# A change to a kernel

A Trainium2 kernel in raw Bass. Each change is traced through the code before it is run; then its result is given, and at the end why.

## The inputs

From the reference program:

~~~python
kernel_name = 'mk_flamingo_gated_d1_seqx_r4_53f67a'
~~~

The reference program's inputs, by name, type and shape:

~~~text
x: float32 [4, 512, 512]
itok_BxS_13_99985: int32 [4, 512]
ctx_2048: float32 [4, 512, 512]
g_xattn: float32 [1]
g_ffn: float32 [1]
L0_ffn_Wr: float32 [512, 8]
L0_ffn_br: float32 [8]
L0_ffn_Wd: float32 [8, 512, 16]
L0_ffn_bd: float32 [8, 16]
L0_ffn_Wu: float32 [8, 16, 512]
L0_ffn_bu: float32 [8, 512]
~~~

## The kernel

This version passes the check below. Parts that the changes do not touch are left out, as marked.

~~~python
import numpy as np
import concourse.bass as bass
from concourse import mybir
from contextlib import ExitStack
def kernel_body(
    nc: bass.Bass,
    x: bass.AP,
    tok: bass.AP,
    ctx_w: bass.AP,
    g_xattn: bass.AP,
    g_ffn: bass.AP,
    Wr: bass.AP,
    br: bass.AP,
    Wd: bass.AP,
    bd: bass.AP,
    Wu: bass.AP,
    bu: bass.AP,
    out: bass.AP,
):
    fp32, fp16 = mybir.dt.float32, mybir.dt.float16
    i32, u32 = mybir.dt.int32, mybir.dt.uint32
    ALU = mybir.AluOpType
    ACT = mybir.ActivationFunctionType
    AX = mybir.AxisListType
    P = 128
    B, S, D = x.shape
    N = B * S
    E = ctx_w.shape[0]
    KC = D // P
    C = N // P
    T = N // P + E - 1
    VOCAB = 25000
    PER_EXPERT = VOCAB // E
    EF, _, R = Wd.shape
    ER = EF * R
    HC = ER + EF
    BONUS = 3.0 * (1.0 - min(1 / 1250, 1.0))
    EPS = 1e-5
    SKIP = 2 * N
    WK = 10
    PK = 15
    SB = 127 + 63 + WK
    ONE_EXP = float(1 << 23)
# ... lines 44 to 46 left out
    with ctx:
        def sb(name, shape, dt=fp32):
            return ctx.enter_context(nc.sbuf_tensor(name, shape, dt))
        def pb(name, shape, dt=fp32):
            return ctx.enter_context(nc.psum_tensor(name, shape, dt))
        def sem(name):
            return ctx.enter_context(nc.semaphore(name))
        ident = sb("ident", [P, P])
        before = sb("before", [P, P])
        ones = sb("ones", [P, P])
# ... lines 57 to 89 left out
        expert_i = sb("expert_i", [P, T], i32)
# ... lines 91 to 93 left out
        sq_act = sb("sq_act", [P, D])
        sq_dve = sb("sq_dve", [P, D])
        row_sq = sb("row_sq", [P, E, KC])
        part_sq = sb("part_sq", [P, E])
        top_sq = sb("top_sq", [1, E])
        top_all = sb("top_all", [P, E])
        half_exp = sb("half_exp", [P, E], i32)
        half_exp_f = sb("half_exp_f", [P, E])
        scale_w = sb("scale_w", [P, E], i32)
# ... lines 103 to 112 left out
        gates_in = sb("gates_in", [P, 2])
        gates = sb("gates", [P, 2])
        wd_nat = sb("wd_nat", [P, EF, KC, R])
        wr_nat = sb("wr_nat", [P, KC, EF])
        w_in_hi = sb("w_in_hi", [P, KC, HC], fp16)
        w_in_lo = sb("w_in_lo", [P, KC, HC], fp16)
        b_in = sb("b_in", [P, HC])
        b_s = sb("b_s", [P, HC])
        wu_nat = sb("wu_nat", [ER, D])
        wu_hi = sb("wu_hi", [ER, D], fp16)
        wu_lo = sb("wu_lo", [ER, D], fp16)
        Q = 32
        Q3 = 3 * Q
        bu_nat = sb("bu_nat", [Q3, D])
# ... lines 127 to 146 left out
        neg_half = sb("neg_half", [P, 1])
        h = sb("h", [P, D])
        hT_hi = sb("hT_hi", [P, KC, P], fp16)
        hT_lo = sb("hT_lo", [P, KC, P], fp16)
        silu = sb("silu", [P, D])
        prod = sb("prod", [P, D])
        pT_hi = sb("pT_hi", [P, KC, P], fp16)
        pT_lo = sb("pT_lo", [P, KC, P], fp16)
# ... lines 155 to 175 left out
        ps_a = pb("ps_a", [P, D])
        ps_pT = pb("ps_pT", [P, KC, P])
        ps_y = pb("ps_y", [P, D])
        ps_h2T = pb("ps_h2T", [P, KC, P])
# ... lines 180 to 184 left out
        s_small = sem("s_small")
        s_gather = [sem(f"s_gather{t}") for t in range(T)]
        s_scatter = sem("s_scatter")
        s_const = sem("s_const")
        s_pool = sem("s_pool")
# ... lines 190 to 196 left out
        s_sq = sem("s_sq")
        s_partsq = sem("s_partsq")
        s_sqT = sem("s_sqT")
        s_topsq = sem("s_topsq")
        s_topall = sem("s_topall")
        s_scale = sem("s_scale")
# ... lines 203 to 206 left out
        s_wlo = sem("s_wlo")
# ... lines 208 to 222 left out
        a_done = sem("a_done")
# ... lines 224 to 227 left out
        pT_lo_done = sem("pT_lo_done")
        y_done = sem("y_done")
        x1_done = sem("x1_done")
        stats2 = sem("stats2")
# ... lines 232 to 256 left out
        FIRST, LAST = -3, T + 3
        def some(k):
            return 0 <= k < T
        def pipeline(eng, step, first):
            for i in range(first, FULL0):
                step(i, some)
            with eng.Fori(FULL0, FULL1) as i:
                step(i, lambda k: True)
            for i in range(FULL1, LAST):
                step(i, some)
        def col(k):
            return bass.ds(k, 1)
        def wait_last(eng, done, k):
            if not (isinstance(k, int) and k == 0):
                eng.wait_ge(done, k)
        AHEAD = 4
        w_banks = [ps_wT, ps_pT, ps_y, ps_o]
        ACT_SQ = [KC] + [KC - 1] * (E - 1)
        act_sq_until = [sum(ACT_SQ[:e + 1]) for e in range(E)]
        @block.sync
        def _(sp):
            sp.dma_start(tok_i[:, :], tok.rearrange("b (q c) -> (b q) c", c=C)).then_inc(s_tok, 16)
            for e in range(E):
                sp.dma_start(w_nat[:, e, :, :], ctx_w[e, :, :].rearrange("(c p) k -> p c k", p=P))\
                  .then_inc(s_wload[e], 16)
            for t in range(T):
                sp.wait_ge(s_gather[t], 16)
                sp.sem_inc(x_in, 1)
            sp.wait_ge(s_scatter, 16 * T)
        @block.gpsimd
        def _(pool):
            g = nc.gpsimd
            g.memset(ident[:, :], 0.0).then_inc(s_pool, 1)
            g.memset(before[:, :], 1.0).then_inc(s_pool, 1)
            g.memset(ones[:, :], 1.0)
            g.memset(neg_half[:, :], -0.5)
            g.iota(count_edge[:, :], pattern=[[P, C]], base=0, channel_multiplier=0,
                   allow_small_or_imprecise_dtypes=True)
            pool.wait_ge(s_pool, 2)
            g.affine_select(out=ident[:, :], in_=ident[:, :], compare_op=ALU.not_equal, fill=1.0,
                            base=0, pattern=[[-1, P]], channel_multiplier=1)
            g.affine_select(out=before[:, :], in_=before[:, :], compare_op=ALU.is_gt, fill=0.0,
                            base=0, pattern=[[1, P]], channel_multiplier=-1)
            g.iota(row_id1[:, :], pattern=[[1, C]], base=1, channel_multiplier=C,
                   allow_small_or_imprecise_dtypes=True)
            g.iota(tile_no[:, :], pattern=[[1, T]], base=0, channel_multiplier=0,
                   allow_small_or_imprecise_dtypes=True)
            g.iota(slot_no[:, :], pattern=[[1, P]], base=0, channel_multiplier=0,
                   allow_small_or_imprecise_dtypes=True).then_inc(s_const, 1)
            g.memset(bu_nat[:, :], 0.0)
            g.memset(w_rep[:, :, :], 0.0)
            g.memset(sq_parts[:, :], 0.0).then_inc(s_const, 1)
            pool.wait_ge(s_gather_rows, 1)
            def gather(t):
                if t < T:
                    g.indirect_dma_start(
                        out=xs[:, t, :], out_offset=None, in_=x_rows[:, :],
                        in_offset=bass.IndirectOffsetOnAxis(ap=gather_rows[:, t:t + 1], axis=0),
                    ).then_inc(s_gather[t], 16)
            for t in range(AHEAD):
                gather(t)
            steps = [0]
            def then(ins):
                steps[0] += 1
                ins.then_inc(rs_step, 1)
                pool.wait_ge(rs_step, steps[0])
            def rstd(n, mv, k, done):
                then(g.tensor_scalar(ve[:, n, k:k + 1], mv[:, 1:2], EPS, None, ALU.add))
                then(g.tensor_tensor(rs[:, n, k:k + 1], ve[:, n, k:k + 1], neg_half[:, :], ALU.pow))
                g.tensor_scalar(mrs[:, n, k:k + 1], mv[:, 0:1], -1.0, rs[:, n, k:k + 1],
                                ALU.mult, ALU.mult).then_inc(done, 1)
            for i in range(FIRST, LAST):
                if 0 <= i + 3 < T:
                    pool.wait_ge(aggr1, i + 4)
                    rstd(0, mv1, i + 3, rstd1)
                gather(i + 3 + AHEAD)
                if 0 <= i - 1 < T:
                    pool.wait_ge(aggr2, i)
                    rstd(1, mv2, i - 1, rstd2)
                if i == 0:
                    pool.wait_ge(s_scatter_rows, 1)
                if 0 <= i - 3 < T:
                    pool.wait_ge(out_done, i - 2)
                    g.indirect_dma_start(
                        out=out_rows[:, :],
                        out_offset=bass.IndirectOffsetOnAxis(ap=scatter_rows[:, i - 3:i - 2], axis=0),
                        in_=xs[:, i - 3, :], in_offset=None,
                        bounds_check=N - 1, oob_is_err=False,
                    ).then_inc(s_scatter, 16)
        @block.tensor
        def _(pe):
            mm, tr = nc.tensor.matmul, nc.tensor.transpose
            def w_blocks(e):
                pe.wait_ge(s_wload[e], 16)
                for kc in range(KC):
                    if e:
                        pe.wait_ge(s_wlo, (e - 1) * KC + kc + 1)
                    for c in range(KC):
                        last = tr(w_banks[kc][:, c, :] if len(w_banks[kc].shape) == 3
                                  else w_banks[kc][:, c * P:(c + 1) * P],
                                  w_nat[:, e, c, kc * P:(kc + 1) * P], ident[:, :])
                    last.then_inc(s_wT, 1)
            def top_norms(pair):
                pe.wait_ge(s_partsq, pair + 1)
                for n in range(2):
                    last = tr(ps_h2T[0:1, n, :], part_sq[:, 2 * pair + n:2 * pair + n + 1], ident[:, :])
                last.then_inc(s_sqT, 1)
                pe.wait_ge(s_topsq, pair + 1)
                mm(ps_h2T[:, 2 + pair, 0:2], ones[0:1, :], top_sq[:, 2 * pair:2 * pair + 2],
                   start=True, stop=True).then_inc(s_topall, 1)
            pe.wait_ge(s_const, 1)
            pe.wait_ge(s_counts, 1)
            mm(ps_hid[:, 0:E], before[:, :], per_row[:, :], start=True, stop=True)
            mm(ps_hid[:, E:2 * E], ones[:, :], per_row[:, :], start=True, stop=True).then_inc(s_rows_mm, 1)
            w_blocks(0)
            pe.wait_ge(s_hot, 1)
            for c in range(C):
                last = mm(ps_hT[:, 0, 0:T], hot_slot[:, c, :], hot_tile[:, c, :],
                          start=(c == 0), stop=(c == C - 1))
            last.then_inc(s_rows_mm, 1)
            top_norms(0)
            w_blocks(1)
            top_norms(1)
            w_blocks(2)
            def split_product(ps, lhs_hi, lhs_lo, e):
                for kc in range(KC):
                    hi = w_hi[:, bass.ds(e, 1), kc, :].rearrange("p e n -> p (e n)")
                    lo = w_lo[:, bass.ds(e, 1), kc, :].rearrange("p e n -> p (e n)")
                    mm(ps[:, :], lhs_hi[:, kc, :], hi, start=(kc == 0), stop=False)
                    mm(ps[:, :], lhs_hi[:, kc, :], lo, start=False, stop=False)
                    last = mm(ps[:, :], lhs_lo[:, kc, :], hi, start=False, stop=(kc == KC - 1))
                return last
            def step(i, has):
                if has(i - 1):
                    k = i - 1
                    pe.wait_ge(prod_done, k + 1)
                    for c in range(KC):
                        last = tr(ps_pT[:, c, :], prod[:, c * P:(c + 1) * P], ident[:, :])
                    last.then_inc(pT_done, 1)
                if has(i):
                    k = i
                    e = pe.value_load(expert_i[0:1, col(k)], min_val=0, max_val=E - 1)
                    if isinstance(k, int) and k == 0:
                        pe.wait_ge(s_wlo, (e + 1) * KC)
                    pe.wait_ge(hT_lo_done, k + 1)
                    split_product(ps_a, hT_hi, hT_lo, e).then_inc(a_done, 1)
                if has(i + 1):
                    k = i + 1
                    pe.wait_ge(normed1, k + 1)
                    for c in range(KC):
                        last = tr(ps_hT[:, c, :], h[:, c * P:(c + 1) * P], ident[:, :])
                    last.then_inc(hT_done, 1)
                if has(i - 2):
                    k = i - 2
                    pe.wait_ge(normed2, k + 1)
                    for c in range(KC):
                        last = tr(ps_h2T[:, c, :], h2[:, c, :], ident[:, :])
                    last.then_inc(h2T_done, 1)
                if has(i - 3):
                    k = i - 3
                    pe.wait_ge(weighted_done, k + 1)
                    wait_last(pe, wtT_lo_done, k)
                    tr(ps_wT[:, 0, :], weighted[:, :], ident[:, :])
                    tr(ps_wT[0:Q3, 1, :], w_rep[:, :, :].rearrange("p a q -> p (a q)"),
                       ident[:, :]).then_inc(wtT_done, 1)
                if has(i - 1):
                    k = i - 1
                    e = pe.value_load(expert_i[0:1, col(k)], min_val=0, max_val=E - 1)
                    pe.wait_ge(pT_lo_done, k + 1)
                    wait_last(pe, x1_done, k)
                    split_product(ps_y, pT_hi, pT_lo, e).then_inc(y_done, 1)
                if has(i - 2):
                    k = i - 2
                    pe.wait_ge(h2T_lo_done, k + 1)
                    wait_last(pe, hid_done, k)
                    for c in range(KC):
                        mm(ps_hid[:, 0:HC], h2T_hi[:, c, :], w_in_hi[:, c, :], start=(c == 0), stop=False)
                        mm(ps_hid[:, 0:HC], h2T_hi[:, c, :], w_in_lo[:, c, :], start=False, stop=False)
                        last = mm(ps_hid[:, 0:HC], h2T_lo[:, c, :], w_in_hi[:, c, :],
                                  start=False, stop=(c == KC - 1))
                    last.then_inc(hid_mm, 1)
                if has(i - 3):
                    k = i - 3
                    pe.wait_ge(wtT_lo_done, k + 1)
                    wait_last(pe, out_done, k)
                    mm(ps_o[:, :], wtT_hi[:, :], wu_hi[:, :], start=True, stop=False)
                    mm(ps_o[:, :], wtT_hi[:, :], wu_lo[:, :], start=False, stop=False)
                    mm(ps_o[:, :], wtT_lo[:, :], wu_hi[:, :], start=False, stop=False)
                    mm(ps_o[:, :], gwT[:, :], bu3[:, :], start=False, stop=True).then_inc(o_mm, 1)
            step(-1, some)
            w_blocks(3)
            pe.wait_ge(s_expert, 1)
            step(0, some)
            pe.wait_ge(s_wlo, E * KC)
            pe.wait_ge(s_ffn_part, 1)
            mm(ps_hid[:, 0:2], ones[:, :], ffn_parts[:, :], start=True, stop=True).then_inc(s_ffn_tot, 1)
            step(1, some)
            pe.wait_ge(s_ffn_w, 1)
            pipeline(pe, step, 2)
        @block.scalar
        def _(act):
            a = nc.scalar.activation
            act.dma_start(gates_in[:, 0:1], g_xattn.rearrange("(a n) -> a n", a=1).to_broadcast([P, 1])).then_inc(s_small, 16)
            act.dma_start(gates_in[:, 1:2], g_ffn.rearrange("(a n) -> a n", a=1).to_broadcast([P, 1])).then_inc(s_small, 16)
            act.dma_start(b_in[:, 0:ER], bd.rearrange("(a e) r -> a (e r)", a=1).to_broadcast([P, ER])).then_inc(s_small, 16)
            act.dma_start(b_in[:, ER:HC], br.rearrange("(a e) -> a e", a=1).to_broadcast([P, EF])).then_inc(s_small, 16)
            act.dma_start(wr_nat[:, :, :], Wr.rearrange("(p c) e -> p c e", c=KC)).then_inc(s_small, 16)
            act.dma_start(wd_nat[:, :, :, :], Wd.rearrange("e (p c) r -> p e (c r)", c=KC)).then_inc(s_small, 16)
            act.dma_start(wu_nat[:, :], Wu.rearrange("e r d -> (e r) d")).then_inc(s_small, 16)
            act.wait_ge(s_const, 2)
            for n in range(3):
                act.dma_start(bu_nat[n * Q:n * Q + EF, :], bu[:, :]).then_inc(s_small, 16)
            def square_sums(e):
                act.wait_ge(s_wload[e], 16)
                for c in range(ACT_SQ[e]):
                    n = 1 + (act_sq_until[e - 1] if e else 0) + c
                    act.wait_ge(s_sq, n)
                    a(sq_act[:, :], w_nat[:, e, c, :], ACT.Square,
                      accum_out=row_sq[:, e, c:c + 1]).then_inc(s_sq, 1)
            def high_parts(e):
                act.wait_ge(s_scale, e // 2 + 1)
                for kc in range(KC):
                    act.wait_ge(s_wT, e * KC + kc + 1)
                    bank = w_banks[kc]
                    ps = bank[:, :, :].rearrange("p c q -> p (c q)") if len(bank.shape) == 3 else bank[:, :]
                    a(w_hi[:, e, kc, :], ps, ACT.Copy, scale=s_w[:, e:e + 1]).then_inc(s_whi, 1)
            def ffn_squares():
                act.wait_ge(s_small, 16 * 10)
                act.wait_ge(s_sq, 1 + act_sq_until[-1])
                parts = [(wd_nat[:, :, :, :], sq_act[:, :].rearrange("p (e c r) -> p e c r", c=KC, r=R), P),
                         (wr_nat[:, :, :], sq_act[:, 0:KC * EF].rearrange("p (c e) -> p c e", e=EF), P),
                         (b_in[0:1, :], sq_act[0:1, 0:HC], 1),
                         (wu_nat[:, :], sq_act[:, :], ER),
                         (bu_nat[0:EF, :], sq_act[0:EF, :], EF)]
                act.wait_ge(s_ffn_scale, 1)
                for n, (src, dst, rows) in enumerate(parts):
                    if n:
                        act.wait_ge(s_ffn_sq, n)
                    a(dst, src, ACT.Square, accum_out=sq_parts[0:rows, n:n + 1]).then_inc(s_ffn_sq, 1)
            def ffn_high_parts():
                act.wait_ge(s_ffn_scale, 2)
                a(w_in_hi[:, :, 0:ER].rearrange("p c (e r) -> p e c r", r=R), wd_nat[:, :, :, :],
                  ACT.Copy, scale=s_ffn[:, 0:1])
                a(w_in_hi[:, :, ER:HC], wr_nat[:, :, :], ACT.Copy, scale=s_ffn[:, 0:1])
                a(wu_hi[:, :], wu_nat[:, :], ACT.Copy, scale=s_ffn[:, 1:2])
                a(bu3[:, :], bu_nat[:, :], ACT.Copy, scale=s_ffn[0:Q3, 1:2]).then_inc(s_ffn_hi, 1)
            def step(i, has):
                if has(i - 1):
                    k = i - 1
                    act.wait_ge(pT_done, k + 1)
                    wait_last(act, y_done, k)
                    a(pT_hi[:, :, :], ps_pT[:, :, :], ACT.Copy).then_inc(pT_hi_done, 1)
                if has(i - 3):
                    k = i - 3
                    act.wait_ge(gap_done, k + 1)
                    a(half_tanh[:, :], gap[:, :], ACT.Tanh, scale=half_inv[:, :]).then_inc(tanh_done, 1)
                if has(i - 2):
                    k = i - 2
                    act.wait_ge(rstd2, k + 1)
                    wait_last(act, h2T_done, k)
                    a(h2[:, :, :], xs[:, col(k), :].rearrange("p o (q c) -> p c (o q)", c=KC),
                      ACT.Identity, bias=mrs[:, 1, col(k)], scale=rs[:, 1, col(k)]).then_inc(normed2, 1)
                if has(i):
                    k = i
                    act.wait_ge(a_done, k + 1)
                    a(silu[:, :], ps_a[:, :], ACT.Silu, scale=inv_t[:, col(k)]).then_inc(silu_done, 1)
                if has(i + 1):
                    k = i + 1
                    act.wait_ge(hT_done, k + 1)
                    wait_last(act, a_done, k)
                    a(hT_hi[:, :, :], ps_hT[:, :, :], ACT.Copy).then_inc(hT_hi_done, 1)
                if has(i - 2):
                    k = i - 2
                    act.wait_ge(h2T_done, k + 1)
                    wait_last(act, hid_mm, k)
                    a(h2T_hi[:, :, :], ps_h2T[:, :, :], ACT.Copy).then_inc(h2T_hi_done, 1)
                if has(i - 3):
                    k = i - 3
                    act.wait_ge(wtT_done, k + 1)
                    wait_last(act, o_mm, k)
                    a(wtT_hi[:, :], ps_wT[:, 0, :], ACT.Copy)
                    a(gwT[:, :], ps_wT[0:Q3, 1, :], ACT.Copy).then_inc(wtT_hi_done, 1)
                if has(i + 2):
                    k = i + 2
                    act.wait_ge(rstd1, k + 1)
                    wait_last(act, hT_done, k)
                    a(h[:, :], xs[:, col(k), :].rearrange("p o d -> p (o d)"), ACT.Identity,
                      bias=mrs[:, 0, col(k)], scale=rs[:, 0, col(k)]).then_inc(normed1, 1)
            act.wait_ge(s_const, 1)
            a(sq_act[0:1, 0:1], ident[0:1, 0:1], ACT.Silu).then_inc(s_sq, 1)
            act.wait_ge(s_sq, 1)
            square_sums(0)
            square_sums(1)
            square_sums(2)
            high_parts(0)
            square_sums(3)
            high_parts(1)
            act.wait_ge(s_small, 16 * 10)
            a(gates[:, :], gates_in[:, :], ACT.Tanh).then_inc(s_gates, 1)
            step(-2, some)
            high_parts(2)
            step(-1, some)
# ... lines 559 to 565 left out
        def _(dve):
            v = nc.vector
            steps = [0]
            def then(ins):
                steps[0] += 1
                ins.then_inc(s_route, 1)
                dve.wait_ge(s_route, steps[0])
# ... lines 573 to 577 left out
            for e in range(1, E):
                last = v.tensor_scalar(ge[:, e, :], tok_i[:, :], float(e * PER_EXPERT), None, ALU.is_ge)
            then(last)
            then(v.tensor_tensor(member[:, :, :], ge[:, 0:E, :], ge[:, 1:E + 1, :], ALU.subtract))
            v.reduce_sum(per_row[:, :], member[:, :, :], axis=AX.X).then_inc(s_counts, 1)
            then(v.tensor_tensor_scan(run[:, :], member[:, :, :].rearrange("p e c -> p (e c)"),
                                      zeros[:, :], 0.0, ALU.add, ALU.add))
            then(v.tensor_copy(prev_end[:, 1:E],
                               run[:, :].rearrange("p (e c) -> p e c", c=C)[:, 0:E - 1, C - 1]))
            dve.wait_ge(s_const, 1)
            dve.wait_ge(s_rows_mm, 1)
            then(v.tensor_tensor(over[:, :, :], ps_hid[:, E:2 * E].unsqueeze(2).to_broadcast([P, E, C]),
                                 count_edge[:, :].unsqueeze(1).to_broadcast([P, E, C]), ALU.is_gt))
            then(v.reduce_sum(tiles_of[:, :], over[:, :, :], axis=AX.X))
            then(v.tensor_tensor_scan(tile_end[:, :], tiles_of[:, :], zeros[:, 0:E], 0.0,
                                      ALU.add, ALU.add))
# ... lines 594 to 597 left out
            then(v.tensor_tensor(cand[:, :, :], run[:, :].rearrange("p (e c) -> p e c", c=C),
                                 shift[:, :].unsqueeze(2).to_broadcast([P, E, C]), ALU.add))
            then(v.tensor_tensor(cand[:, :, :], cand[:, :, :], member[:, :, :], ALU.mult))
            then(v.reduce_sum(slot1[:, :], cand[:, :, :].rearrange("p e c -> p c e"), axis=AX.X))
            then(v.tensor_copy(slot_i[:, :], slot1[:, :]))
            v.tensor_scalar(tile_i[:, :], slot_i[:, :], 7, None, ALU.logical_shift_right)
            then(v.tensor_scalar(in_tile_i[:, :], slot_i[:, :], P - 1, None, ALU.bitwise_and))
            v.tensor_copy(tile_f[:, :], tile_i[:, :])
            then(v.tensor_copy(in_tile_f[:, :], in_tile_i[:, :]))
            then(v.tensor_tensor(is_tile[:, :, :], tile_f[:, :].unsqueeze(2).to_broadcast([P, C, T]),
                                 tile_no[:, :].unsqueeze(1).to_broadcast([P, C, T]), ALU.is_equal))
            v.tensor_tensor(hot_tile[:, :, :], is_tile[:, :, :],
                            row_id1[:, :].unsqueeze(2).to_broadcast([P, C, T]), ALU.mult)
            v.tensor_tensor(hot_slot[:, :, :], in_tile_f[:, :].unsqueeze(2).to_broadcast([P, C, P]),
                            slot_no[:, :].unsqueeze(1).to_broadcast([P, C, P]),
                            ALU.is_equal).then_inc(s_hot, 1)
            def square_sums(e):
                dve.wait_ge(s_wload[e], 16)
                for c in range(ACT_SQ[e], KC):
                    then(v.tensor_tensor_reduce(
                        out=sq_dve[:, :], in0=w_nat[:, e, c, :], in1=w_nat[:, e, c, :], scale=1.0,
                        scalar=0.0, op0=ALU.mult, op1=ALU.add, accum_out=row_sq[:, e, c:c + 1]))
            def top_rows(pair):
                dve.wait_ge(s_sq, 1 + act_sq_until[2 * pair + 1])
                v.reduce_max(part_sq[:, 2 * pair:2 * pair + 2], row_sq[:, 2 * pair:2 * pair + 2, :],
                             axis=AX.X).then_inc(s_partsq, 1)
            def scales(pair):
                two = slice(2 * pair, 2 * pair + 2)
                dve.wait_ge(s_sqT, pair + 1)
                v.reduce_max(top_sq[:, two], ps_h2T[0:1, 0:2, :], axis=AX.X).then_inc(s_topsq, 1)
                dve.wait_ge(s_topall, pair + 1)
                then(v.tensor_copy(top_all[:, two], ps_h2T[:, 2 + pair, 0:2]))
                then(v.tensor_scalar(half_exp[:, two], top_all[:, two].bitcast(i32), 24, None,
                                     ALU.logical_shift_right))
                v.tensor_scalar(scale_w[:, two], half_exp[:, two], -ONE_EXP, SB * ONE_EXP,
                                ALU.mult, ALU.add).then_inc(s_scale, 1)
            def low_parts(e):
                for kc in range(KC):
                    dve.wait_ge(s_whi, e * KC + kc + 1)
                    bank = w_banks[kc]
                    ps = bank[:, :, :].rearrange("p c q -> p (c q)") if len(bank.shape) == 3 else bank[:, :]
                    v.scalar_tensor_tensor(w_lo[:, e, kc, :], ps, s_w[:, e:e + 1], w_hi[:, e, kc, :],
                                           ALU.mult, ALU.subtract).then_inc(s_wlo, 1)
            def row_numbers():
                dve.wait_ge(s_rows_mm, 2)
                then(v.tensor_copy(row1[:, :], ps_hT[:, 0, 0:T]))
                v.tensor_scalar(gather_rows[:, :], row1[:, :], -1.0, 0.0, ALU.add, ALU.max)\
                 .then_inc(s_gather_rows, 1)
                then(v.tensor_scalar(pad[:, :], row1[:, :], 0.0, float(SKIP), ALU.is_equal, ALU.mult))
                then(v.tensor_tensor(scatter_f[:, :], row1[:, :], pad[:, :], ALU.add))
                v.tensor_scalar(scatter_rows[:, :], scatter_f[:, :], -1.0, None, ALU.add)\
                 .then_inc(s_scatter_rows, 1)
            def experts():
                for e in range(E - 1):
                    last = v.tensor_scalar(past[:, e, :], tile_no[:, :], tile_end[:, e:e + 1], None, ALU.is_ge)
                then(last)
                then(v.reduce_sum(expert_f[:, :], past[:, :, :].rearrange("p e t -> p t e"), axis=AX.X))
                v.tensor_copy(expert_i[:, :], expert_f[:, :]).then_inc(s_expert, 1)
            def tables():
                then(v.tensor_copy(half_exp_f[:, :], half_exp[:, :]))
                for e in range(E):
                    last = v.tensor_scalar(exp_of[:, e, :], expert_f[:, :], float(e),
                                           half_exp_f[:, e:e + 1], ALU.is_equal, ALU.mult)
                then(last)
                then(v.reduce_sum(exp_t[:, :], exp_of[:, :, :].rearrange("p e t -> p t e"), axis=AX.X))
                v.tensor_scalar(prod_bits[:, :], exp_t[:, :], -ONE_EXP, (SB - PK) * ONE_EXP,
                                ALU.mult, ALU.add)
                then(v.tensor_scalar(inv_bits[:, :], exp_t[:, :], ONE_EXP, (254 - SB) * ONE_EXP,
                                     ALU.mult, ALU.add))
                then(v.tensor_tensor(inv2[:, :], inv_t, inv_t, ALU.mult))
                then(v.tensor_tensor(inv3[:, :], inv2[:, :], inv_t, ALU.mult))
                dve.wait_ge(s_gates, 1)
                v.tensor_scalar(b_in[:, ER:HC], b_in[:, ER:HC], BONUS, None, ALU.add).then_inc(s_ffn_scale, 1)
                v.tensor_scalar(y_t[:, :], inv3[:, :], gates[:, 0:1], 2.0 ** PK, ALU.mult,
                                ALU.mult).then_inc(s_tables, 1)
            def ffn_scales():
                dve.wait_ge(s_ffn_sq, 5)
                then(v.reduce_sum(ffn_parts[:, 0:1], sq_parts[:, 0:3], axis=AX.X))
                then(v.tensor_scalar(ffn_parts[0:1, 0:1], ffn_parts[0:1, 0:1], 1.0, None, ALU.add))
                v.reduce_sum(ffn_parts[:, 1:2], sq_parts[:, 3:5], axis=AX.X).then_inc(s_ffn_part, 1)
                dve.wait_ge(s_ffn_tot, 1)
                then(v.tensor_copy(ffn_tot[:, :], ps_hid[:, 0:2]))
                then(v.tensor_scalar(ffn_half[:, :], ffn_tot[:, :].bitcast(i32), 24, None,
                                     ALU.logical_shift_right))
                then(v.tensor_scalar(ffn_inv_bits[:, :], ffn_half[:, :], ONE_EXP, (254 - SB) * ONE_EXP,
                                     ALU.mult, ALU.add))
                then(v.tensor_scalar(ffn_bits[:, :], ffn_half[:, :], -ONE_EXP, SB * ONE_EXP,
# ... lines 685 to 704 left out
            def gate(n):
                v.memset(gate_cell[:, n:n + 1], 0.0)
            def step(i, has):
                if has(i - 1):
                    k = i - 1
# ... lines 710 to 712 left out
                if has(i - 3):
# ... lines 714 to 724 left out
                    v.tensor_scalar(w_rep[:, :, 0:EF], w8[:, :].unsqueeze(1).to_broadcast([P, 3, EF]),
                                    s_ffn[:, 0:1], None, ALU.mult).then_inc(weighted_done, 1)
                if has(i + 3):
                    k = i + 3
                    dve.wait_ge(x_in, k + 1)
                    wait_last(dve, aggr1, k)
                    gate(0)
                    v.bn_stats(st1[:, :], xs[:, col(k), :].rearrange("p o d -> p (o d)")).then_inc(stats1, 1)
                    dve.wait_ge(stats1, k + 1)
                    wait_last(dve, rstd1, k)
# ... lines 735 to 746 left out
                if has(i - 2):
                    k = i - 2
                    dve.wait_ge(h2T_hi_done, k + 1)
                    v.tensor_tensor(h2T_lo[:, :, :], ps_h2T[:, :, :], h2T_hi[:, :, :],
                                    ALU.subtract).then_inc(h2T_lo_done, 1)
                if has(i - 3):
                    k = i - 3
                    dve.wait_ge(wtT_hi_done, k + 1)
                    v.tensor_tensor(wtT_lo[:, :], ps_wT[:, 0, :], wtT_hi[:, :], ALU.subtract)
                    v.tensor_tensor(gwT[Q:Q + EF, :], ps_wT[Q:Q + EF, 1, :], gwT[Q:Q + EF, :],
                                    ALU.subtract).then_inc(wtT_lo_done, 1)
                if has(i - 1):
                    k = i - 1
                    row = xs[:, col(k), :].rearrange("p o d -> p (o d)")
                    dve.wait_ge(y_done, k + 1)
                    v.scalar_tensor_tensor(row, ps_y[:, :], y_t[:, col(k)], row,
                                           ALU.mult, ALU.add).then_inc(x1_done, 1)
                    dve.wait_ge(x1_done, k + 1)
# ... lines 765 to 770 left out
                    v.bn_aggr(mv2[:, :], st2[:, :]).then_inc(aggr2, 1)
                if has(i - 2):
                    k = i - 2
                    dve.wait_ge(hid_mm, k + 1)
                    wait_last(dve, weighted_done, k)
                    v.tensor_tensor(hid[:, :], ps_hid[:, 0:HC], b_s[:, :], ALU.add).then_inc(hid_done, 1)
                    dve.wait_ge(hid_done, k + 1)
                    gate(4)
                    v.max(top8[:, :], hid[:, ER:HC]).then_inc(top_done, 1)
                    dve.wait_ge(top_done, k + 1)
                    v.tensor_tensor(gap[:, :], top8[:, 0:1], top8[:, 1:2], ALU.subtract).then_inc(gap_done, 1)
                    v.max_index(arg8[:, :], top8[:, :], hid[:, ER:HC]).then_inc(arg_done, 1)
                    dve.wait_ge(arg_done, k + 1)
                    v.tensor_copy(arg8f[:, :], arg8[:, :]).then_inc(argf_done, 1)
                    dve.wait_ge(argf_done, k + 1)
                    v.tensor_scalar(half_first[:, :], slot_no[:, 0:EF], arg8f[:, 0:1], 0.5,
                                    ALU.is_equal, ALU.mult)
                    v.tensor_scalar(half_second[:, :], slot_no[:, 0:EF], arg8f[:, 1:2], 0.5,
                                    ALU.is_equal, ALU.mult).then_inc(halves_done, 1)
                    dve.wait_ge(halves_done, k + 1)
                    v.tensor_tensor(half_sum[:, :], half_first[:, :], half_second[:, :], ALU.add)
                    v.tensor_tensor(half_dif[:, :], half_first[:, :], half_second[:, :],
                                    ALU.subtract).then_inc(mix_done, 1)
                if has(i - 3):
                    k = i - 3
                    row = xs[:, col(k), :].rearrange("p o d -> p (o d)")
                    dve.wait_ge(o_mm, k + 1)
                    v.scalar_tensor_tensor(row, ps_o[:, :], out_coef[:, :], row,
                                           ALU.mult, ALU.add).then_inc(out_done, 1)
            square_sums(1)
            row_numbers()
            top_rows(0)
            experts()
            square_sums(2)
            scales(0)
            low_parts(0)
            square_sums(3)
            top_rows(1)
            step(-3, some)
            scales(1)
            low_parts(1)
            step(-2, some)
            low_parts(2)
            step(-1, some)
            low_parts(3)
            tables()
            step(0, some)
            ffn_scales()
            ffn_low_parts()
            pipeline(dve, step, 1)
_INS = ['x', 'itok_BxS_13_99985', 'ctx_2048', 'g_xattn', 'g_ffn', 'L0_ffn_Wr', 'L0_ffn_br',
        'L0_ffn_Wd', 'L0_ffn_bd', 'L0_ffn_Wu', 'L0_ffn_bu']
_OUTS = [((4, 512, 512), 'float32')]
def kernel(**inputs):
    import numpy as _np
# ... lines 826 to 830 left out
    for name in _INS:
        a = _np.ascontiguousarray(inputs[name])
        arrays[f"in_{name}_dram"] = a
        args.append(nc.dram_tensor(f"in_{name}_dram", a.shape, _mybir.dt.from_np(a.dtype), kind="ExternalInput").ap())
    for i, (shape, dtype) in enumerate(_OUTS):
        dt = _mybir.dt.from_np(_np.dtype(dtype))
        args.append(nc.dram_tensor(f"out_{i}_dram", shape, dt, kind="ExternalOutput").ap())
    kernel_body(nc, *args)
    r = _run(nc, [arrays], core_ids=[0])
    got = tuple(r.results[0][f"out_{i}_dram"] for i in range(len(_OUTS)))
    return got[0]
~~~

## The check

Each version is built for the chip and then run in the instruction-level simulator with its race detector on. The run must end, and the outputs must be finite and agree with the reference within bounds. A version can fail by a data race, a semaphore race, a deadlock, NaN or inf, wrong values, a read of memory that it has not written, or a refusal by the build. The simulator fills memory that was never written with NaN and refuses most reads of bytes that still belong to an earlier tile.

## Change 1, to the kernel above

~~~diff
--- before.py
+++ after.py
@@ -271,7 +271,9 @@
                 eng.wait_ge(done, k)
         AHEAD = 4
         w_banks = [ps_wT, ps_pT, ps_y, ps_o]
-        ACT_SQ = [KC] + [KC - 1] * (E - 1)
+        ACT_SQ = [KC, KC] + [KC - 1] * (E - 2)
+        GROUPS = [(0, 1), (1, 2), (2, 4)]
+        group_of = [n for n, (e0, e1) in enumerate(GROUPS) for _ in range(e0, e1)]
         act_sq_until = [sum(ACT_SQ[:e + 1]) for e in range(E)]
         @block.sync
         def _(sp):
@@ -279,6 +281,16 @@
             for e in range(E):
                 sp.dma_start(w_nat[:, e, :, :], ctx_w[e, :, :].rearrange("(c p) k -> p c k", p=P))\
                   .then_inc(s_wload[e], 16)
+            sp.dma_start(gates_in[:, 0:1], g_xattn.rearrange("(a n) -> a n", a=1).to_broadcast([P, 1])).then_inc(s_small, 16)
+            sp.dma_start(gates_in[:, 1:2], g_ffn.rearrange("(a n) -> a n", a=1).to_broadcast([P, 1])).then_inc(s_small, 16)
+            sp.dma_start(b_in[:, 0:ER], bd.rearrange("(a e) r -> a (e r)", a=1).to_broadcast([P, ER])).then_inc(s_small, 16)
+            sp.dma_start(b_in[:, ER:HC], br.rearrange("(a e) -> a e", a=1).to_broadcast([P, EF])).then_inc(s_small, 16)
+            sp.dma_start(wr_nat[:, :, :], Wr.rearrange("(p c) e -> p c e", c=KC)).then_inc(s_small, 16)
+            sp.dma_start(wd_nat[:, :, :, :], Wd.rearrange("e (p c) r -> p e (c r)", c=KC)).then_inc(s_small, 16)
+            sp.dma_start(wu_nat[:, :], Wu.rearrange("e r d -> (e r) d")).then_inc(s_small, 16)
+            sp.wait_ge(s_const, 2)
+            for n in range(3):
+                sp.dma_start(bu_nat[n * Q:n * Q + EF, :], bu[:, :]).then_inc(s_small, 16)
             for t in range(T):
                 sp.wait_ge(s_gather[t], 16)
                 sp.sem_inc(x_in, 1)
@@ -286,13 +298,13 @@
         @block.gpsimd
         def _(pool):
             g = nc.gpsimd
+            g.memset(neg_half[:, :], -0.5).then_inc(s_pool, 1)
+            g.memset(before[:, :], 1.0).then_inc(s_pool, 1)
             g.memset(ident[:, :], 0.0).then_inc(s_pool, 1)
-            g.memset(before[:, :], 1.0).then_inc(s_pool, 1)
             g.memset(ones[:, :], 1.0)
-            g.memset(neg_half[:, :], -0.5)
             g.iota(count_edge[:, :], pattern=[[P, C]], base=0, channel_multiplier=0,
                    allow_small_or_imprecise_dtypes=True)
-            pool.wait_ge(s_pool, 2)
+            pool.wait_ge(s_pool, 3)
             g.affine_select(out=ident[:, :], in_=ident[:, :], compare_op=ALU.not_equal, fill=1.0,
                             base=0, pattern=[[-1, P]], channel_multiplier=1)
             g.affine_select(out=before[:, :], in_=before[:, :], compare_op=ALU.is_gt, fill=0.0,
@@ -356,13 +368,14 @@
                                   else w_banks[kc][:, c * P:(c + 1) * P],
                                   w_nat[:, e, c, kc * P:(kc + 1) * P], ident[:, :])
                     last.then_inc(s_wT, 1)
-            def top_norms(pair):
-                pe.wait_ge(s_partsq, pair + 1)
-                for n in range(2):
-                    last = tr(ps_h2T[0:1, n, :], part_sq[:, 2 * pair + n:2 * pair + n + 1], ident[:, :])
+            def top_norms(n):
+                e0, e1 = GROUPS[n]
+                pe.wait_ge(s_partsq, n + 1)
+                for e in range(e0, e1):
+                    last = tr(ps_h2T[0:1, e - e0, :], part_sq[:, e:e + 1], ident[:, :])
                 last.then_inc(s_sqT, 1)
-                pe.wait_ge(s_topsq, pair + 1)
-                mm(ps_h2T[:, 2 + pair, 0:2], ones[0:1, :], top_sq[:, 2 * pair:2 * pair + 2],
+                pe.wait_ge(s_topsq, n + 1)
+                mm(ps_h2T[:, 2, e0:e1], ones[0:1, :], top_sq[:, e0:e1],
                    start=True, stop=True).then_inc(s_topall, 1)
             pe.wait_ge(s_const, 1)
             pe.wait_ge(s_counts, 1)
@@ -375,8 +388,9 @@
                           start=(c == 0), stop=(c == C - 1))
             last.then_inc(s_rows_mm, 1)
             top_norms(0)
+            top_norms(1)
             w_blocks(1)
-            top_norms(1)
+            top_norms(2)
             w_blocks(2)
             def split_product(ps, lhs_hi, lhs_lo, e):
                 for kc in range(KC):
@@ -386,7 +400,11 @@
                     mm(ps[:, :], lhs_hi[:, kc, :], lo, start=False, stop=False)
                     last = mm(ps[:, :], lhs_lo[:, kc, :], hi, start=False, stop=(kc == KC - 1))
                 return last
+            def expert_of(k):
+                return pe.value_load(expert_i[0:1, col(k)], min_val=0, max_val=E - 1)
             def step(i, has):
+                e_last = expert_of(i - 1) if has(i - 1) else None
+                e_now = expert_of(i) if has(i) else None
                 if has(i - 1):
                     k = i - 1
                     pe.wait_ge(prod_done, k + 1)
@@ -395,11 +413,10 @@
                     last.then_inc(pT_done, 1)
                 if has(i):
                     k = i
-                    e = pe.value_load(expert_i[0:1, col(k)], min_val=0, max_val=E - 1)
                     if isinstance(k, int) and k == 0:
-                        pe.wait_ge(s_wlo, (e + 1) * KC)
+                        pe.wait_ge(s_wlo, (e_now + 1) * KC)
                     pe.wait_ge(hT_lo_done, k + 1)
-                    split_product(ps_a, hT_hi, hT_lo, e).then_inc(a_done, 1)
+                    split_product(ps_a, hT_hi, hT_lo, e_now).then_inc(a_done, 1)
                 if has(i + 1):
                     k = i + 1
                     pe.wait_ge(normed1, k + 1)
@@ -421,10 +438,9 @@
                        ident[:, :]).then_inc(wtT_done, 1)
                 if has(i - 1):
                     k = i - 1
-                    e = pe.value_load(expert_i[0:1, col(k)], min_val=0, max_val=E - 1)
                     pe.wait_ge(pT_lo_done, k + 1)
                     wait_last(pe, x1_done, k)
-                    split_product(ps_y, pT_hi, pT_lo, e).then_inc(y_done, 1)
+                    split_product(ps_y, pT_hi, pT_lo, e_last).then_inc(y_done, 1)
                 if has(i - 2):
                     k = i - 2
                     pe.wait_ge(h2T_lo_done, k + 1)
@@ -456,16 +472,6 @@
         @block.scalar
         def _(act):
             a = nc.scalar.activation
-            act.dma_start(gates_in[:, 0:1], g_xattn.rearrange("(a n) -> a n", a=1).to_broadcast([P, 1])).then_inc(s_small, 16)
-            act.dma_start(gates_in[:, 1:2], g_ffn.rearrange("(a n) -> a n", a=1).to_broadcast([P, 1])).then_inc(s_small, 16)
-            act.dma_start(b_in[:, 0:ER], bd.rearrange("(a e) r -> a (e r)", a=1).to_broadcast([P, ER])).then_inc(s_small, 16)
-            act.dma_start(b_in[:, ER:HC], br.rearrange("(a e) -> a e", a=1).to_broadcast([P, EF])).then_inc(s_small, 16)
-            act.dma_start(wr_nat[:, :, :], Wr.rearrange("(p c) e -> p c e", c=KC)).then_inc(s_small, 16)
-            act.dma_start(wd_nat[:, :, :, :], Wd.rearrange("e (p c) r -> p e (c r)", c=KC)).then_inc(s_small, 16)
-            act.dma_start(wu_nat[:, :], Wu.rearrange("e r d -> (e r) d")).then_inc(s_small, 16)
-            act.wait_ge(s_const, 2)
-            for n in range(3):
-                act.dma_start(bu_nat[n * Q:n * Q + EF, :], bu[:, :]).then_inc(s_small, 16)
             def square_sums(e):
                 act.wait_ge(s_wload[e], 16)
                 for c in range(ACT_SQ[e]):
@@ -474,7 +480,7 @@
                     a(sq_act[:, :], w_nat[:, e, c, :], ACT.Square,
                       accum_out=row_sq[:, e, c:c + 1]).then_inc(s_sq, 1)
             def high_parts(e):
-                act.wait_ge(s_scale, e // 2 + 1)
+                act.wait_ge(s_scale, group_of[e] + 1)
                 for kc in range(KC):
                     act.wait_ge(s_wT, e * KC + kc + 1)
                     bank = w_banks[kc]
@@ -542,8 +548,8 @@
                     wait_last(act, hT_done, k)
                     a(h[:, :], xs[:, col(k), :].rearrange("p o d -> p (o d)"), ACT.Identity,
                       bias=mrs[:, 0, col(k)], scale=rs[:, 0, col(k)]).then_inc(normed1, 1)
-            act.wait_ge(s_const, 1)
-            a(sq_act[0:1, 0:1], ident[0:1, 0:1], ACT.Silu).then_inc(s_sq, 1)
+            act.wait_ge(s_pool, 1)
+            a(sq_act[0:1, 0:1], neg_half[0:1, :], ACT.Silu).then_inc(s_sq, 1)
             act.wait_ge(s_sq, 1)
             square_sums(0)
             square_sums(1)
@@ -617,19 +623,19 @@
                     then(v.tensor_tensor_reduce(
                         out=sq_dve[:, :], in0=w_nat[:, e, c, :], in1=w_nat[:, e, c, :], scale=1.0,
                         scalar=0.0, op0=ALU.mult, op1=ALU.add, accum_out=row_sq[:, e, c:c + 1]))
-            def top_rows(pair):
-                dve.wait_ge(s_sq, 1 + act_sq_until[2 * pair + 1])
-                v.reduce_max(part_sq[:, 2 * pair:2 * pair + 2], row_sq[:, 2 * pair:2 * pair + 2, :],
-                             axis=AX.X).then_inc(s_partsq, 1)
-            def scales(pair):
-                two = slice(2 * pair, 2 * pair + 2)
-                dve.wait_ge(s_sqT, pair + 1)
-                v.reduce_max(top_sq[:, two], ps_h2T[0:1, 0:2, :], axis=AX.X).then_inc(s_topsq, 1)
-                dve.wait_ge(s_topall, pair + 1)
-                then(v.tensor_copy(top_all[:, two], ps_h2T[:, 2 + pair, 0:2]))
-                then(v.tensor_scalar(half_exp[:, two], top_all[:, two].bitcast(i32), 24, None,
+            def top_rows(n):
+                e0, e1 = GROUPS[n]
+                dve.wait_ge(s_sq, 1 + act_sq_until[e1 - 1])
+                v.reduce_max(part_sq[:, e0:e1], row_sq[:, e0:e1, :], axis=AX.X).then_inc(s_partsq, 1)
+            def scales(n):
+                e0, e1 = GROUPS[n]
+                dve.wait_ge(s_sqT, n + 1)
+                v.reduce_max(top_sq[:, e0:e1], ps_h2T[0:1, 0:e1 - e0, :], axis=AX.X).then_inc(s_topsq, 1)
+                dve.wait_ge(s_topall, n + 1)
+                then(v.tensor_copy(top_all[:, e0:e1], ps_h2T[:, 2, e0:e1]))
+                then(v.tensor_scalar(half_exp[:, e0:e1], top_all[:, e0:e1].bitcast(i32), 24, None,
                                      ALU.logical_shift_right))
-                v.tensor_scalar(scale_w[:, two], half_exp[:, two], -ONE_EXP, SB * ONE_EXP,
+                v.tensor_scalar(scale_w[:, e0:e1], half_exp[:, e0:e1], -ONE_EXP, SB * ONE_EXP,
                                 ALU.mult, ALU.add).then_inc(s_scale, 1)
             def low_parts(e):
                 for kc in range(KC):
@@ -797,20 +803,21 @@
                     dve.wait_ge(o_mm, k + 1)
                     v.scalar_tensor_tensor(row, ps_o[:, :], out_coef[:, :], row,
                                            ALU.mult, ALU.add).then_inc(out_done, 1)
-            square_sums(1)
             row_numbers()
             top_rows(0)
             experts()
+            scales(0)
+            top_rows(1)
+            low_parts(0)
+            scales(1)
             square_sums(2)
-            scales(0)
-            low_parts(0)
             square_sums(3)
-            top_rows(1)
+            top_rows(2)
+            low_parts(1)
             step(-3, some)
-            scales(1)
-            low_parts(1)
+            scales(2)
+            low_parts(2)
             step(-2, some)
-            low_parts(2)
             step(-1, some)
             low_parts(3)
             tables()
~~~

### Trace

1. The hunks in order, facts only.
- `ACT_SQ` becomes [4,4,3,3], so `act_sq_until` = [4,8,11,14]. `GROUPS` = (0,1),(1,2),(2,4), and `group_of` = [0,1,2,2].
- SP: seven small loads, a wait `s_const` 2, and three `bu_nat` loads are added, all incrementing `s_small`.
- Pool: `neg_half` is now the first memset, and three memsets increment `s_pool`; the wait is 3.
- PE `top_norms(n)`: `ps_h2T` slots 0,1 and slot 2 columns e0:e1. It is called 0,1 before `w_blocks(1)` and 2 before `w_blocks(2)`.
- PE `step`: both `value_load`s of `expert_i` move to the top.
- ACT: DMAs and the `s_const` waits are gone; `s_scale` is waited at `group_of[e] + 1`; the warm-up Silu reads `neg_half` after `s_pool` 1.
- DVE: `top_rows` and `scales` go by group; the start-up order changes, and `square_sums(1)` is gone.

2. Small loads. Seven plus three increments of 16 give 160, and the printed waits are `act.wait_ge(s_small, 16 * 10)`, the full total, so no partial count is relied on. The Trainium skill's page on DMA says that only the full count means all data landed, and this wait satisfies that. Could the `bu_nat` loads meet the pool memset? `sp.wait_ge(s_const, 2)` stands before them, and the increment sits on the last memset after `bu_nat` and `w_rep`. Pool reaches it with no help from SP, so SP's later `x_in` loop is only delayed.

3. Removed ACT waits. What did `s_const` 2 cover on ACT? `accum_out=sq_parts[...]` overwrites pool's zeros. `ffn_squares` waits `s_small` 160, which includes loads issued only after `s_const` 2, so the memset is still ordered first. `w_rep` is zeroed by pool and written by DVE in `step` for k=0 (i=3). That write follows pool's gathers, `s_gather`, `x_in`, and those gathers come after the memset and `pool.wait_ge(s_gather_rows, 1)`. Is that completion or just issue? The `s_small`→`s_gates`→`tables()` chain carries completion of `s_const` 2 to DVE. Closed.

4. Warm-up. `neg_half[0:1, :]` is [1,1] and matches `sq_act[0:1, 0:1]`. `s_pool` increments come from one engine in the order `neg_half`, `before`, `ident`, and value 1 can be reached only by the first on a FIFO queue. The Trainium skill's GPSIMD page warns that consecutive Pool instructions are no barrier between cores. Completion of an instruction needs all eight cores, and each core takes them in order, so the first memset completes no later than the second. `affine_select` on `ident` and `before` follows `pool.wait_ge(s_pool, 3)`, which covers all three. `neg_half` as pow operand comes much later and is covered by the same wait.

5. Square counts. ACT: Silu gives `s_sq` 1, expert 0 takes it to 5, expert 1 to 9, expert 2 to 12, expert 3 to 15. `top_rows(0)` waits 5, `top_rows(1)` waits 9, `top_rows(2)` waits 1+14=15. Is every `row_sq` cell written? Experts 0,1: c 0..3 by ACT. Experts 2,3: c 0..2 by ACT, c 3 by DVE `range(3, 4)` under `then`, before `top_rows(2)`. Complete.

6. `ps_h2T` is [128,4,128] fp32, 2048 bytes, one bank. Does PE enter the bank while DVE reads it?
- Group 0: transpose to slot 0, `s_sqT` 1; DVE `reduce_max` of [1,1,128], `s_topsq` 1; PE waits it, then mm to slot 2 column 0, `s_topall` 1; DVE copies under `then`.
- Group 1's transpose waits `s_partsq` 2, incremented by `top_rows(1)`, which DVE runs after `scales(0)`, whose copy has been waited on.
- Group 2 waits `s_partsq` 3, after `scales(1)`.
- The next writer, `h2T` at i=2, waits `normed2`, which depends on `aggr2` from DVE long after `scales(2)`.
No overlap. `start=True` clears bits only, as the PSUM page states, and each result is a single matmul. All slots and columns read were written: slot 0 and 1 for the pair, columns 2:4 for the last.

7. Deadlock, run in order.
- PE: `w_blocks(0)` gives `s_wT` 4, then the hot matmul gives `s_rows_mm` 2. DVE `row_numbers`, `top_rows(0)` (needs `s_sq` 5), `experts`, `scales(0)`: PE serves it in `top_norms(0)`. `s_scale` 1.
- DVE `top_rows(1)` needs `s_sq` 9, given by ACT. PE transposes, then waits `s_topsq` 2, which lies behind DVE `low_parts(0)`. Is that a cycle? `low_parts(0)` needs `s_whi` 4; ACT `high_parts(0)` needs `s_scale` 1 and `s_wT` 4, both held, after `square_sums(2)`, which needs only its load. So it ends, `s_wlo` 4, and `scales(1)` runs. `s_scale` 2.
- DVE `square_sums(2)`, `(3)`, `top_rows(2)`: `s_sq` 15 comes from ACT `square_sums(3)`, directly after `high_parts(0)`. PE `w_blocks(1)` needs `s_wlo` 1..4, held; `s_wT` 8.
- ACT `high_parts(1)`: `s_scale` 2, `s_wT` 8, held. DVE `low_parts(1)`: `s_wlo` 8.
- PE `top_norms(2)` has `s_partsq` 3 and waits `s_topsq` 3, behind `low_parts(1)` and `step(-3)`. That step has only i+3=0: `x_in` 1, served by SP. `scales(2)` follows, `s_scale` 3.

8. Onward.
- ACT `step(-2)` wants `rstd1` 1: DVE `step(-3)` and pool i=-3 give it. Then `high_parts(2)` waits `group_of[2] + 1` = 3 and `s_wT` 12, from PE `w_blocks(2)` with `s_wlo` 5..8. DVE `low_parts(2)` now precedes `step(-2)`.
- Does ACT need DVE `step(-2)` before `high_parts(2)`? No: only ACT `step(-1)` waits `rstd1` 2, after `high_parts(2)`.
- PE `step(-1)` needs `normed1` 1, from ACT `step(-2)`, held. `w_blocks(3)` needs `s_wlo` 12, held. DVE `step(-1)` needs `hT_hi_done` 1 from ACT `step(-1)`.
- The ACT lines after `step(-1)`, and parts of DVE `step`, are left out; expert 3 would wait `s_scale` 3, already there. No cycle.

9. Expert registers. `step(-1)`: both `None`. `step(0)`: `e_now` of tile 0, after `s_expert` 1. `step(1)`: tiles 0 and 1. Loop: i-1 and i. i=19=T: only `e_last` for tile 18. i=20 and 21: neither, and the uses are guarded by the same `has`. `expert_i` is not rewritten, so the earlier load sees the same value. Two values live together instead of one; the number of loads is unchanged.

10. Scales per group. `scale_w` columns are written before the matching `s_scale`; ACT reads `s_w` after it, and DVE reads it after `s_whi`. `tables()` reads all of `half_exp` after `scales(2)`, whose write was under `then`. The one-column matmul and reduce have legal shapes: K=1, 128 outputs, N=1.

11. Weighing. No fault found. The riskiest new access is group 1's transpose into slot 0 of the `ps_h2T` bank, beside DVE's copy of group 0; `pe.wait_ge(s_partsq, n + 1)` closes it, since `top_rows(1)` follows `scales(0)`. Second is PE blocked on `s_topsq` 2 while DVE is in `low_parts(0)`, closed by `s_wT` 4 already given. The forecast is that the version passes, with some doubt left to unprinted lines and register use on PE.

Verdict before the run: it passes the check (chance of passing: 90 in 100).

### Result

The version passed the check.

## Why change 1 passed

A near version failed with a data race:

~~~text
RaceCondition: Single-core race (core 0)
WRITE(before) without proper synchronization with prior op READ(before) which is Activation instruction #1, but this WRITE is only synchronized with Activation instructions through #0.
Prior Instruction I-1676 : ACT Activation wait:S[s_pool]>=1 out=[dt.float32@sq_act_set:[[512, 1], [1, 1]]] in=[dt.float32@before_set:[[128, 1], [1, 1]], 0, 1, 0] func=ActivationFunctionType.Silu  update:S[s_sq]++1
[cut]
~~~

From that version to this one:

~~~diff
--- before.py
+++ after.py
@@ -299,11 +299,11 @@
         def _(pool):
             g = nc.gpsimd
+            g.memset(neg_half[:, :], -0.5).then_inc(s_pool, 1)
             g.memset(before[:, :], 1.0).then_inc(s_pool, 1)
             g.memset(ident[:, :], 0.0).then_inc(s_pool, 1)
             g.memset(ones[:, :], 1.0)
-            g.memset(neg_half[:, :], -0.5)
             g.iota(count_edge[:, :], pattern=[[P, C]], base=0, channel_multiplier=0,
                    allow_small_or_imprecise_dtypes=True)
-            pool.wait_ge(s_pool, 2)
+            pool.wait_ge(s_pool, 3)
             g.affine_select(out=ident[:, :], in_=ident[:, :], compare_op=ALU.not_equal, fill=1.0,
                             base=0, pattern=[[-1, P]], channel_multiplier=1)
@@ -550,5 +550,5 @@
                       bias=mrs[:, 0, col(k)], scale=rs[:, 0, col(k)]).then_inc(normed1, 1)
             act.wait_ge(s_pool, 1)
-            a(sq_act[0:1, 0:1], before[0:1, 0:1], ACT.Silu).then_inc(s_sq, 1)
+            a(sq_act[0:1, 0:1], neg_half[0:1, :], ACT.Silu).then_inc(s_sq, 1)
             act.wait_ge(s_sq, 1)
             square_sums(0)
~~~

The most fragile spot is the warm-up Silu, which now starts at `act.wait_ge(s_pool, 1)`, before Pool has finished its constants. Its source has to be written before the read, and no later write may be unordered with that read. `g.memset(neg_half[:, :], -0.5).then_inc(s_pool, 1)` is the first increment, so value 1 covers the write, and no printed line writes `neg_half` again.

In the near version `s_pool` 1 came from the memset of `before`, and the Silu read `before[0:1, 0:1]`. Pool then rewrote `before` in place with `affine_select`. Pool waited only on its own `s_pool`, so nothing made that write follow the ACT read. The message names this pair: WRITE(before) against READ(before), the Activation that waits `S[s_pool]>=1`. That is a write after read, and the rule comes from the message: the write must be synchronized with the prior read.

The change closes it by moving the read to a constant that is not rewritten. The original kernel was protected differently: its Silu read `ident` after `act.wait_ge(s_const, 1)`, past the in-place `affine_select`. `pool.wait_ge(s_pool, 3)` keeps all three memsets, `ident` as the third, ahead of the in-place selects.

On a chip. No chip run of this version is shown, and a pass in the simulator leaves that open.

The trace in hindsight. The forecast was right, but step 4, the step on the decisive spot, closed only half of it. It showed that `neg_half` is written before the Silu and that the selects follow `s_pool` 3. It did not ask whether Pool later overwrites what ACT reads, which is the fault of the near version. Step 11 put the main risk on the `ps_h2T` bank instead; its closing line there, `pe.wait_ge(s_partsq, n + 1)`, holds. On recount 160 for `s_small`, 5, 9 and 15 for `s_sq`, and T of 19 all stand. Step 8 rested on left-out lines for `hT_hi_done` and the ACT tail, and step 10 on the unprinted tie between `s_w` and `scale_w`. The pass settles the doubts about a cycle and about PE registers for the build and simulator.

To carry over. When a start-up read is moved ahead of the wait for finished constants, check both that its source is already written and that no later in-place rewrite, such as an `affine_select`, is unordered with the read.
